# A change to a kernel

A Trainium2 kernel in raw Bass. Each change is traced through the code before it is run; then its result is given, and at the end why.

## The inputs

From the reference program:

~~~python
kernel_name = 'mk_adaln_d2_jaxref_r8_c3ef0d'
~~~

The reference program's inputs, by name, type and shape:

~~~text
L0_attn_x: float32 [8, 512, 128]
L0_attn_Wqkv: float32 [128, 384]
L0_attn_bqkv: float32 [384]
L0_attn_Wout: float32 [128, 128]
L0_attn_bout: float32 [128]
L0_ffn_w_gate: float32 [352, 128]
L0_ffn_w_up: float32 [352, 128]
L0_ffn_w_down: float32 [128, 352]
L0_c: float32 [8, 128]
L0_wmod: float32 [128, 768]
L1_attn_w_qkv: float32 [384, 128]
L1_attn_b_qkv: float32 [384]
L1_attn_w1_write: float32 [64, 128]
L1_attn_w2_write: float32 [64, 128]
L1_attn_w1_read: float32 [64, 128]
L1_attn_w2_read: float32 [64, 128]
L1_attn_w_out: float32 [128, 128]
L1_attn_b_out: float32 [128]
L1_attn_decay_logits: float32 [16]
L1_attn_bias_scale: float32 [16]
L1_ffn_w1_w: float32 [512, 128]
L1_ffn_w1_s: float32 [512]
L1_ffn_w2_w: float32 [512, 128]
L1_ffn_w2_s: float32 [512]
L1_ffn_h1_w: float32 [512, 512]
L1_ffn_h1_s: float32 [512]
L1_ffn_h2_w: float32 [512, 512]
L1_ffn_h2_s: float32 [512]
L1_ffn_w3_w: float32 [128, 512]
L1_ffn_w3_s: float32 [128]
L1_c: float32 [8, 128]
L1_wmod: float32 [128, 768]
~~~

## The kernel

This version passes the check below. Parts that the changes do not touch are left out, as marked.

~~~python
from contextlib import ExitStack
import concourse.bass as bass
import numpy as np
from concourse import mybir
F32 = mybir.dt.float32
F16 = mybir.dt.float16
BF16 = mybir.dt.bfloat16
I32 = mybir.dt.int32
ACT = mybir.ActivationFunctionType
ALU = mybir.AluOpType
AX = mybir.AxisListType
ds = bass.ds
P = 128
B, T, D = 8, 512, 128
NT = T // P
FF = 352
FB = FF // 16
HID = 512
NO = HID // P
H, DH = 16, 8
NL = 6
EPS = 1e-5
FP4_MAX = 6.0
BELOW_ONE = 1.0 - 2.0 ** -24
ROUND_HALF = 1.5 * 2.0 ** 22
PI = (0, 0, 0, 1, 1, 2)
PJ = (1, 2, 3, 2, 3, 3)
class Seq:
    def __init__(self, reg, s):
        self.reg, self.s = reg, s
    def __add__(self, n):
        return Seq(self.reg + n, self.s + n)
    def __sub__(self, n):
        return Seq(self.reg - n, self.s - n)
    def __mul__(self, n):
        return self.reg * n
class Count:
    def __init__(self, nc, ctx, name, turned=None, dma=False):
        self.sem, self.n, self.dma = ctx.enter_context(nc.semaphore(name)), 0, dma
        self.starts, self.ends = {}, {}
        if turned is not None:
            turned.append(self)
    def begin(self, b):
        self.s = b.s
        self.starts[b.s] = self.n
    def end(self):
        self.ends[self.s] = self.n
    def __call__(self, inst, n=1):
        inst.then_inc(self.sem, n)
        self.n += n
        return self, self.n
    def whole(self, b):
        return (self, self.ends[b.s]) if b.s in self.ends else None
    def part(self, b, k):
        return (self, self.starts[b.s] + k) if b.s in self.starts else None
    def zero(self):
        self.n = 0
        self.starts.clear()
        self.ends.clear()
def wait(eng, *marks):
    latest = {}
    for m in marks:
        if m is not None and m[1] > 0:
            latest[m[0]] = max(latest.get(m[0], 0), m[1])
    for c, n in latest.items():
        eng.wait_ge(c.sem, n)
def weave(main, side=(), every=1, steps=1):
    side = iter(side)
    for n, _ in enumerate(main):
        for _ in range((n + 1) * steps // every - n * steps // every):
            next(side, None)
    for _ in side:
        pass
def tiles(ap, n=NT):
    return ap.rearrange("p (t c) -> p t c", t=n)
def over(ap, n):
    return ap.rearrange("p (o c) -> p o c", o=1).to_broadcast([ap.shape[0], n, ap.shape[1]])
def each(ap, n):
    return ap.rearrange("p (c o) -> p c o", o=1).to_broadcast([ap.shape[0], ap.shape[1], n])
def build(nc, t, out, phases=4):
    pe, dve, act, pool, sp = nc.tensor, nc.vector, nc.scalar, nc.gpsimd, nc.sync
    ctx = ExitStack()
    with ctx:
        def sb(name, cols, dt=F32, rows=P, at=ctx):
            return at.enter_context(nc.sbuf_tensor(name, [rows, cols], dt))[:, :]
        bank = [ctx.enter_context(nc.psum_tensor(f"bank{i}", [P, 512], F32))[:, :] for i in range(8)]
        s_gate = ctx.enter_context(nc.semaphore("s_gate"))
        gates = [0]
        s_arrive = ctx.enter_context(nc.semaphore("s_arrive"))
        s_go = [(e, ctx.enter_context(nc.semaphore(f"s_go{i}"))) for i, e in enumerate((pe, dve, act, pool))]
        def turn(counts):
            for e, _ in s_go:
                e.drain().then_inc(s_arrive, 1)
            sp.wait_ge(s_arrive, len(s_go))
            for c in counts:
                if c.n and c.dma:
                    sp.wait_ge(c.sem, c.n)
            for c in counts:
                if c.n:
                    sp.sem_clear(c.sem)
                c.zero()
            sp.sem_clear(s_arrive)
            for e, go in s_go:
                sp.sem_inc(go, 1)
            for e, go in s_go:
                e.wait_ge(go, 1)
                e.sem_clear(go)
        def gate():
            gates[0] += 5
            for e in (pe, dve, act, pool, sp):
                e.drain().then_inc(s_gate, 1)
            for e in (pe, dve, act, pool, sp):
                e.wait_ge(s_gate, gates[0])
        X = sb("X", B * T)
        ident = sb("ident", P)
# ... lines 116 to 118 left out
        chan = {n: sb(n, B) for n in ("ca0", "sa0", "ca1", "sa1", "cb1", "sb1")}
        row = {n: sb(n, B * D) for n in ("ga1", "bg1", "gb1")}
# ... lines 121 to 125 left out
        with pre:
            LX = Count(nc, ctx, "LX")
            LW = Count(nc, ctx, "LW")
            G = Count(nc, ctx, "preG")
            V = Count(nc, ctx, "preV")
            A = Count(nc, ctx, "preA")
            M = Count(nc, ctx, "preM")
# ... lines 133 to 169 left out
            for l in range(2):
                for b in range(B):
                    k = 1 + (l * B + b) % 4
                    if (l * B + b) >= 4:
                        wait(pe, last[k])
                    mm = M(pe.matmul(bank[k], cs[l][:, b:b + 1].to_broadcast([P, P]), wmod[l][:, 2 * D:6 * D], start=True, stop=True))
                    wait(act, mm)
# ... lines 177 to 179 left out
            for l in range(2):
                mm = M(pe.matmul(bank[5][:, l * D:(l + 1) * D], bv[l].to_broadcast([P, P]), wo[l], start=True, stop=True))
            wait(dve, mm, last[k], last[1 + (k - 2) % 4], loaded)
            for l in range(2):
                v = V(dve.tensor_tensor(bvo[l], bank[5][:, l * D:(l + 1) * D], bout[l], ALU.add))
# ... lines 185 to 195 left out
            v = V(dve.tensor_tensor(tiles(row["gb1"], B), tiles(row["gb1"], B), over(w3s, B), ALU.mult))
            wait(sp, loaded, x_in)
            gate()
        def norm_steps(b, V, G, xh, free):
            Xb = X[:, ds(b * T, T)]
            for i in range(NT):
                v = V(dve.bn_stats(stats[:, i * 6:i * 6 + 6], Xb[:, i * D:(i + 1) * D]))
            yield
            wait(dve, v)
            for i in range(NT):
                v = V(dve.bn_aggr(mv[:, 2 * i:2 * i + 2], stats[:, i * 6:i * 6 + 6]))
            wait(dve, v)
            v = V(dve.tensor_scalar(ve, tiles(mv)[:, :, 1], EPS, None, ALU.add))
            wait(pool, v)
            g = G(pool.tensor_tensor(rstd, ve, neghalf[:, 0:NT], ALU.pow))
            yield
            yield
            wait(dve, g, *free)
            for i in range(NT):
                v = V(dve.tensor_scalar(xh[:, i * D:(i + 1) * D], Xb[:, i * D:(i + 1) * D], mv[:, 2 * i:2 * i + 1], rstd[:, i:i + 1], ALU.subtract, ALU.mult))
                if i % 2:
                    yield
            return v
        def norm_rows(*args):
            steps = norm_steps(*args)
            while True:
                try:
                    next(steps)
                except StopIteration as end:
                    return end.value
        def run_pairs(counts, first, body, last):
            first(Seq(0, 0))
            turn(counts)
            with nc.Fori(0, B // 2 - 1) as i:
                body(Seq(i * 2, 0))
                body(Seq(i * 2 + 1, 1))
                turn(counts)
            body(Seq(B - 2, 0))
            last(Seq(B - 1, 1))
        ph, turned = ExitStack(), []
        with ph:
            SCALE = float(D) ** -0.5
            VA, GA_, PA, AA = (Count(nc, ph, n, turned) for n in ("1VA", "1GA", "1PA", "1AA"))
            VB, GB_, PB, AB = (Count(nc, ph, n, turned) for n in ("1VB", "1GB", "1PB", "1AB"))
            LW = Count(nc, ph, "1LW")
# ... lines 241 to 246 left out
            E_ = [sb(f"E{i}", T, at=ph) for i in range(2)]
            PT = sb("PT", NT * T, at=ph)
# ... lines 249 to 255 left out
            gate()
            def stage_a(b):
                p = b.s % 2
                for c in (VA, GA_, PA, AA):
                    c.begin(b)
                v = norm_rows(b, VA, GA_, xh[p], [PA.whole(b - 2)])
                yield
                wait(pe, v, AA.whole(b - 1))
                for i in range(NT):
                    m = pe.transpose(psT[:, i * P:(i + 1) * P], xh[p][:, i * P:(i + 1) * P], ident)
                m = PA(m)
                yield
                wait(dve, m, PA.whole(b - 2))
                v = VA(dve.tensor_scalar(hT[p], psT, chan["ca0"][:, ds(b.reg, 1)], chan["sa0"][:, ds(b.reg, 1)], ALU.mult, ALU.add))
                yield
                wait(pe, v, VA.whole(b - 1), AA.whole(b - 1))
                mq = PA(pe.matmul(psQ, wqkv[:, 0:D], hT[p], start=True, stop=True))
                mk = PA(pe.matmul(psK, wqkv[:, D:2 * D], hT[p], start=True, stop=True))
                for i in range(NT):
                    m = pe.matmul(psT[:, i * P:(i + 1) * P], hT[p][:, i * P:(i + 1) * P], wqkv[:, 2 * D:3 * D], start=True, stop=True)
                    mv_ = PA(m)
                yield
                wait(dve, mq, PB.whole(b - 2))
                VA(dve.tensor_scalar(qT[p], psQ, bq[:, 0:1], SCALE, ALU.add, ALU.mult))
                wait(act, mk, PB.whole(b - 2))
                AA(act.activation(kT[p], psK, ACT.Identity, bias=bq[:, 1:2]))
                wait(act, mv_)
                AA(act.activation(v_[p], psT, ACT.Copy))
                for c in (VA, GA_, PA, AA):
                    c.end()
            def stage_b(b):
                p = b.s % 2
                for c in (VB, GB_, PB, AB):
# ... lines 289 to 296 left out
                def scores(a):
                    wait(pe, exp[a - 2] if a >= 2 else AB.whole(b - 1))
                    if a == 0:
                        wait(pe, VA.whole(b), AA.whole(b))
                    sm[a] = PB(pe.matmul(psS[a % 2], qT[p][:, a * P:(a + 1) * P], kT[p], start=True, stop=True))
                scores(0)
                for a in range(NT):
# ... lines 304 to 306 left out
                    if a == 0:
                        wait(dve, AB.whole(b - 1))
                    v = VB(dve.tensor_reduce(nm[:, a:a + 1], psS[a % 2], AX.X, ALU.max, negate=True))
                    wait(act, v)
# ... lines 311 to 343 left out
                yield
                wait(dve, m, rs, GB_.whole(b - 1))
                for a in range(NT):
                    v = VB(dve.scalar_tensor_tensor(Y[:, a * D:(a + 1) * D], psY[:, a * D:(a + 1) * D], rsum[:, a:a + 1], row["ga0"][:, ds(b * D, D)], ALU.mult, ALU.mult))
# ... lines 348 to 354 left out
            gate()
        def fp4(V, src, dst, n, tmps, free):
            amax, scale, inv, u, w = (x[:, 0:c] for x, c in zip(tmps, (n, n, n, n * 16, n * 16)))
            wait(dve, *free)
# ... lines 359 to 377 left out
        ph, turned = ExitStack(), []
        with ph:
            FP = 3 * P
            LW, VW, PW, AW = (Count(nc, ph, n) for n in ("2LW", "2VW", "2PW", "2AW"))
            VA, GA_, PA, AA = (Count(nc, ph, n, turned) for n in ("2VA", "2GA", "2PA", "2AA"))
            VB, GB_, PB, AB = (Count(nc, ph, n, turned) for n in ("2VB", "2GB", "2PB", "2AB"))
# ... lines 384 to 411 left out
            gate()
            def stage_a(b):
                p = b.s % 2
                for c in (VA, GA_, PA, AA):
                    c.begin(b)
                v = norm_rows(b, VA, GA_, xh[p], [PA.whole(b - 2)])
                yield
                wait(pool, v, VA.whole(b - 1))
                g = GA_(pool.tensor_tensor(tiles(hm), tiles(xh[p]), over(row["cb0"][:, ds(b * D, D)], NT), ALU.mult))
                yield
                wait(dve, g)
                v = VA(dve.tensor_tensor(tiles(hm), tiles(hm), over(row["sb0"][:, ds(b * D, D)], NT), ALU.add))
                wait(dve, v)
                v = fp4(VA, hm, xq, T // 16, tmps, [PA.whole(b - 1)])
                yield
                wait(pe, v, AA.whole(b - 1))
                for i in range(NT):
                    m = pe.transpose(psT[:, i * P:(i + 1) * P], xq[:, i * P:(i + 1) * P], ident)
                m = PA(m)
                wait(act, m, PA.whole(b - 2))
                a = AA(act.activation(xqT[p], psT, ACT.Copy))
                yield
                wait(pe, a, AA.whole(b - 1), VA.whole(b - 1))
                sil, prod = [], []
                for i in range(NT):
                    if i >= 2:
                        wait(pe, sil[i - 2], prod[i - 2])
                    mg = PA(pe.matmul(psG[i % 2][:, 0:FF], xqT[p][:, i * P:(i + 1) * P], wT["wg"][:, 0:FF], start=True, stop=True))
                    mu = PA(pe.matmul(psU[i % 2][:, 0:FF], xqT[p][:, i * P:(i + 1) * P], wT["wu"][:, 0:FF], start=True, stop=True))
                    wait(act, mg, prod[i - 2] if i >= 2 else VA.whole(b - 1))
                    sil.append(AA(act.activation(g_[i % 2], psG[i % 2][:, 0:FF], ACT.Silu)))
                    wait(dve, mu, sil[i], VB.whole(b - 2))
                    prod.append(VA(dve.tensor_tensor(h_[p][:, i * FP:i * FP + FF], psU[i % 2][:, 0:FF], g_[i % 2], ALU.mult)))
                    yield
                for c in (VA, GA_, PA, AA):
                    c.end()
            def stage_b(b):
                p = b.s % 2
                for c in (VB, GB_, PB, AB):
                    c.begin(b)
                Xb = X[:, ds(b * T, T)]
                ev, down = [], []
                for j in range(2):
                    v = fp4(VB, h_[p][:, j * 2 * FP:(j + 1) * 2 * FP], hq[:, j * 2 * FP:(j + 1) * 2 * FP], 2 * FP // 16, tmps, [VA.whole(b), PB.whole(b - 1)])
                    yield
                    for i in (2 * j, 2 * j + 1):
                        wait(pe, v, ev[i - 2] if i >= 2 else AB.whole(b - 1))
                        for k in range(3):
                            m = pe.transpose(psH[i % 2][:, k * P:(k + 1) * P], hq[:, i * FP + k * P:i * FP + (k + 1) * P], ident)
                        m = PB(m)
                        wait(act, m, down[i - 2] if i >= 2 else PB.whole(b - 1))
                        ev.append(AB(act.activation(hqT[i % 2], psH[i % 2][:, 0:FP], ACT.Copy)))
                        yield
                        wait(pe, ev[i])
                        if i == 0:
                            wait(pe, VB.whole(b - 1))
                        for k in range(3):
                            m = pe.matmul(psY[:, i * D:(i + 1) * D], hqT[i % 2][:, k * P:(k + 1) * P], wT["wd"][:, k * P:(k + 1) * P], start=k == 0, stop=k == 2)
                        down.append(PB(m))
                        yield
                wait(dve, down[3], GB_.whole(b - 1))
                v = VB(dve.tensor_tensor(tiles(Y), tiles(psY), over(row["gb0"][:, ds(b * D, D)], NT), ALU.mult))
                wait(pool, v)
                GB_(pool.tensor_tensor(Xb, Xb, Y, ALU.add))
                for c in (VB, GB_, PB, AB):
                    c.end()
# ... lines 478 to 483 left out
        ph, turned = ExitStack(), []
        with ph:
            SCALE = float(DH) ** -0.5
            HH, NR, KX = H // 2, NL * H, T * (NT - 1) // 2
            R1, R2 = 3 * DH, 3 * DH + 3 * NL
            LW, VW, GW, AW = (Count(nc, ph, n) for n in ("3LW", "3VW", "3GW", "3AW"))
            VA, GA_, PA, AA = (Count(nc, ph, n, turned) for n in ("3VA", "3GA", "3PA", "3AA"))
            VB, GB_, PB, AB = (Count(nc, ph, n, turned) for n in ("3VB", "3GB", "3PB", "3AB"))
            DW = Count(nc, ph, "3DW", turned, dma=True)
            DR = [Count(nc, ph, f"3DR{f}", turned, dma=True) for f in range(2)]
            scr = {n: nc.dram_tensor(f"scr_{n}", [2, k, r, w], F16, kind="Internal").ap()
# ... lines 495 to 502 left out
            VH = DH + 1
# ... lines 504 to 508 left out
            W = sb("W", H * P, at=ph)
            Dq, Dk = sb("Dq", T, rows=NR, at=ph), sb("Dk", KX, rows=NR, at=ph)
            QO = [sb(f"QO{f}", HH * T, F16, at=ph) for f in range(2)]
            KA = [sb(f"KA{f}", HH * KX, F16, at=ph) for f in range(2)]
            KB = [sb(f"KB{f}", HH * T, F16, at=ph) for f in range(2)]
            KC = [sb(f"KC{f}", HH * T, F16, at=ph) for f in range(2)]
            E_ = [sb(f"3E{i}", T, at=ph) for i in range(3)]
            PT = [sb(f"3PT{i}", NT * (NT + 1) // 2 * P, at=ph) for i in range(4)]
# ... lines 517 to 538 left out
            for a in range(1, NT):
                g = GW(pool.iota(Dk[:, off[a]:off[a + 1]], pattern=[[-1, P * a]], base=P * a, channel_multiplier=0, **flag))
            wait(act, ld)
            AW(act.activation(lg, lg, ACT.Sigmoid))
            a_ = AW(act.activation(lgc, lgc, ACT.Sigmoid))
# ... lines 544 to 562 left out
            gate()
            def stage_a(b, scored):
                p = b.s % 2
                for c in (VA, GA_, PA, AA, DW, *DR):
# ... lines 567 to 571 left out
                yield
                wait(pe, v, VA.whole(b - 1), AA.whole(b - 1))
                for i in range(NT):
                    m = pe.transpose(psA[:, i * P:(i + 1) * P], xh[:, i * P:(i + 1) * P], ident)
# ... lines 576 to 580 left out
                for j in range(2):
                    wait(pe, free)
                    m = PA(pe.matmul(psA, wqkv[:, j * D:(j + 1) * D], hT[:, 1:T + 1], start=True, stop=True))
                    yield
                    wait(dve, m, GA_.whole(b - 1))
                    free = VA(dve.tensor_scalar(x32[j], psA, bqk[:, j:j + 1], -SCALE if j == 0 else 1.0, ALU.add, ALU.mult))
                    yield
# ... lines 588 to 595 left out
                yield
                wait(act, m, scored.get((b.s - 2, "v")))
                free = AA(act.activation(vv[p][:, 0:NT * H * VH].rearrange("p (i h e) -> p i h e", i=NT, h=H)[:, :, :, 0:DH],
                                         psA.rearrange("p (i h e) -> p i h e", i=NT, h=H), ACT.Copy))
                vs = free
                mult = []
                for s in range(8):
# ... lines 603 to 608 left out
                    yield
                    wait(act, m, mult[s - 2] if s >= 2 else GA_.whole(b - 1))
                    free = AA(act.activation(cp[s % 2], psA[:, 0:4 * NR], ACT.Copy))
                    wait(pool, free)
                    mult.append(GA_(pool.tensor_tensor(M[:, s * 2 * NR:(s + 1) * 2 * NR], cp[s % 2][:, 0:2 * NR], cp[s % 2][:, 2 * NR:4 * NR], ALU.mult)))
                    if s == 1:
                        wait(sp, lo, vs, *(r.whole(b - 2) for r in DR))
                        DW(sp.dma_start(scr["std"][p].rearrange("k p t -> p k t"), rows_of(std, 4)), 16)
                        for r in range(1, NT):
# ... lines 618 to 634 left out
                for _ in range(3):
                    for out_, x_, y_ in ((nh, rn, rn), (nh, nh, n2)):
                        wait(pool, GA_(pool.tensor_tensor(out_, x_, y_, ALU.mult)))
                    wait(pool, GA_(pool.tensor_scalar(nh, nh, -0.5, 1.5, ALU.mult, ALU.add)))
                    g = GA_(pool.tensor_tensor(rn, rn, nh, ALU.mult))
                    wait(pool, g)
# ... lines 641 to 645 left out
                for j in range(2):
# ... lines 647 to 655 left out
                    yield
                    wait(dve, a, GA_.whole(b - 1))
                    if j == 0:
                        for r in range(1, NT):
# ... lines 660 to 670 left out
                def fetch(f, what):
                    by_head = lambda x, k: x[p][k].rearrange("(d h) t -> d h t", h=H)[:, f * HH:(f + 1) * HH, :]
                    for dst, n, r0, rows, kinds in what:
                        for k, kind in enumerate(kinds):
                            last = DR[f](sp.dma_start(dst[f][r0 + k * rows:r0 + (k + 1) * rows, :].rearrange("p (h t) -> p h t", h=HH), by_head(scr[n], kind)), 16)
                    return last
                for_qk = ((QO, "std", 0, DH, (0, 0, 1)), (KA, "kx", 0, DH, (0, 1, 0)), (KB, "std", 0, DH, (2, 3, 2)))
                for_lines = ((QO, "dq", R1, NL, (0, 0, 1)), (QO, "raw", R2, NL, (0, 0, 1)),
                             (KA, "dk", R1, NL, (0, 1, 0)), (KC, "raw", R2, NL, (2, 3, 2)))
                wait(sp, d, scored.get((b.s - 1, 0)))
                fetch(0, for_qk)
                wait(sp, g, free)
# ... lines 683 to 695 left out
            NU = len(units)
            blocks = [(a, k) for u in units for a in u for k in range(a + 1)]
            first_of = [sum(a + 1 for v in units[:x] for a in v) for x in range(NU)]
            def stage_b(bs, scored):
                exp, tr, ev, sc_, fin, inc, tw, av = ({} for _ in range(8))
                last = {}
                mark = last.get
                def at(g):
                    return bs[g // H], g % H
                def places(u):
                    return [(a, i * P) for i, a in enumerate(units[u % NU])]
                def width(u):
                    return sum(a + 1 for a in units[u % NU]) * P
                def scores(u):
                    b, h = at(u // NU)
                    f, hh = divmod(h, HH)
                    wait(pe, exp.get(u - 3))
                    if hh == 0 and u % NU == 0:
                        wait(pe, ready[b.s, f] if b.s else None)
                    ps = psS[u % 3]
                    for a, c in places(u):
# ... lines 717 to 725 left out
                def incidences(g):
                    b, h = at(g)
                    f, hh = divmod(h, HH)
                    wait(pe, mark("psI"))
                    if hh == 0:
                        wait(pe, ready[b.s, f] if b.s else None)
                    for a in range(NT):
                        c = hh * T + a * P
                        m = pe.matmul(psI[:, a * P:(a + 1) * P], QO[f][:, c:c + P], KC[f][:, c:c + P], start=True, stop=True)
                    inc[g] = PB(m)
                def weigh(g):
                    h = g % H
                    wait(dve, inc[g])
                    tw[g] = last["psI"] = VB(dve.tensor_tensor(tiles(tW[g % 2]), tiles(psI), over(W[:, h * P:(h + 1) * P], NT), ALU.mult))
                def softmax(u):
# ... lines 741 to 744 left out
                    for a, c in places(u):
                        if a:
                            wait(dve, fin.get(u - NU))
                            low[a] = VB(dve.tensor_reduce(mo[:, a:a + 1], ps[:, c:c + P * a], AX.X, ALU.min))
                    wait(dve, exp.get(u - 3))
                    for a, c in places(u):
                        wait(dve, low.get(a))
                        own = ps[:, c + P * a:c + P * (a + 1)]
                        n = NT * (u // NU % 2) + a
                        fin[u] = VB(dve.tensor_tensor_reduce(out=own, in0=own, in1=tW[g % 2][:, a * P:(a + 1) * P], scale=1.0,
                                                             scalar=mo[:, a:a + 1] if a else 1e30, op0=ALU.add, op1=ALU.min, accum_out=nm[:, n:n + 1]))
                    wait(act, fin[u], tr.get(u - 3))
                    for a, c in places(u):
                        n = NT * (u // NU % 2) + a
                        exp[u] = AB(act.activation(E_[u % 3][:, c:c + P * (a + 1)], ps[:, c:c + P * (a + 1)], ACT.Exp, bias=nm[:, n:n + 1], scale=-1.0))
                def turn_exp(u):
                    wait(pe, exp[u], ev.get(u - 2))
                    for c in range(0, width(u), P):
                        m = pe.transpose(psP[u % 2][:, c:c + P], E_[u % 3][:, c:c + P], ident)
                    tr[u] = PB(m)
                def keep_exp(u):
                    g, c = u // NU, first_of[u % NU] * P
                    wait(act, tr[u], av.get(g - 4))
                    ev[u] = AB(act.activation(PT[g % 4][:, c:c + width(u)], psP[u % 2][:, 0:width(u)], ACT.Copy))
                def values(g, k):
                    b = at(g)[0]
                    if k == 0:
                        wait(pe, ev[NU * (g + 1) + NU - 1], AA.whole(b), mark("psO") if g % 4 == 0 else None)
                    for a0, a1 in ((k, 2), (max(k, 2), NT)):
                        if a0 < a1:
                            n = blocks.index((a0, k))
                            step = 1 if a0 < 2 else 3
                            for x in (g, g + 1):
                                h = x % H
                                r, c = 32 * (h % 4), (k * H + h) * VH
                                m = pe.matmul(psO[r:r + 32, a0 * P:a1 * P], vv[b.s % 2][:, c:c + 32],
                                              tiles(PT[x % 4], len(blocks))[:, n:n + (a1 - a0 - 1) * step + 1:step, :],
                                              start=k == a0 == 0, stop=k == a1 - 1, skip_group_check=True)
                    if k == NT - 1:
                        av[g] = av[g + 1] = scored[b.s, "v"] = PB(m)
                def gather(g):
                    wait(act, av[g], mark("oS"))
                    last["psO"] = AB(act.activation(oS, psO, ACT.Copy))
                def turn_out(g):
                    wait(pe, mark("psO"), mark("psI"))
                    for i in range(NT):
                        m = pe.transpose(psI[:, i * P:(i + 1) * P], oS[:, i * P:(i + 1) * P], ident)
                    last["oS"] = PB(m)
                def normalise(g):
                    g4 = g % H // 4
                    pv = psI.rearrange("p (i j e) -> p i j e", i=NT, j=4)
                    rv = rs.rearrange("p (i j o) -> p i j o", i=NT, j=4)
                    wait(dve, mark("oS"))
                    v = VB(dve.reciprocal(rv, pv[:, :, :, DH:DH + 1]))
                    wait(dve, v, mark("O"))
                    last["psI"] = last["normed"] = VB(dve.tensor_tensor(O.rearrange("p (i j e) -> p i j e", i=NT, j=H)[:, :, 4 * g4:4 * g4 + 4, :],
                                                      pv[:, :, :, 0:DH], rv.to_broadcast([P, NT, 4, DH]), ALU.mult))
                def turn_rows(b):
                    wait(pe, mark("normed"), mark("psI"))
                    for i in range(NT):
                        m = pe.transpose(psI[:, i * P:(i + 1) * P], O[:, i * P:(i + 1) * P], ident)
                    last["O"] = PB(m)
                def keep_rows(b):
                    wait(act, mark("O"), mark("oT"))
                    last["psI"] = last["rows"] = AB(act.activation(oT, psI, ACT.Copy))
                def project(b):
                    wait(pe, mark("rows"), mark("psI"))
                    for i in range(NT):
                        m = pe.matmul(psI[:, i * D:(i + 1) * D], oT[:, i * P:(i + 1) * P], wo, start=True, stop=True)
                    last["oT"] = PB(m)
                def residual(b):
                    wait(dve, mark("oT"), mark("Y"))
                    last["psI"] = v = VB(dve.tensor_tensor(tiles(Y), tiles(psI), over(row["ga1"][:, ds(b * D, D)], NT), ALU.mult))
                    Xb = X[:, ds(b * T, T)]
                    wait(pool, v, biased[b.s])
                    last["Y"] = GB_(pool.tensor_tensor(Xb, Xb, Y, ALU.add))
                biased = {}
                def bias(b):
                    Xb = X[:, ds(b * T, T)]
                    wait(pool, VA.whole(b))
                    biased[b.s] = GB_(pool.tensor_tensor(tiles(Xb), tiles(Xb), over(row["bg1"][:, ds(b * D, D)], NT), ALU.add))
                then = {}
                after = lambda u, f, *args: then.setdefault(u, []).append((f, args))
                for g in range(1, H * len(bs), 2):
                    u = NU * g
                    for k, n in enumerate(PV):
                        after(u + n, values, g - 1, k)
                    if g % 4 == 3:
                        for n, f in ((7, gather), (8, turn_out), (9, normalise)):
                            after(u + n, f, g)
                    if g % H == H - 1:
                        for n, f in ((11, turn_rows), (12, keep_rows), (14, project), (15, residual)):
                            after(u + n, f, at(g)[0])
                total = NU * H * len(bs)
                scores(0)
                scores(1)
                incidences(0)
                weigh(0)
                for u in range(max(then) + 1):
                    g, x = divmod(u, NU)
                    if u % (NU * H) == 0 and u < total:
                        bias(at(g)[0])
                    if 0 < u <= total:
                        turn_exp(u - 1)
                    if u + 2 < total:
                        scores(u + 2)
                    more = u < total - NU
                    if x == 1 and more:
                        incidences(g + 1)
                    if u < total:
                        softmax(u)
                        if x == 2 and more:
                            weigh(g + 1)
                    yield
                    if 0 < u <= total:
                        keep_exp(u - 1)
                    for f, args in then.get(u, ()):
                        f(*args)
                    yield
            PV = (4, 5, 6, 6)
            def attend(bs, more):
                scored = {}
                for c in (VB, GB_, PB, AB):
                    c.begin(bs[0])
                side = (x for b in (bs if more else bs[:-1]) for x in stage_a(b + 1, scored))
                weave(stage_b(bs, scored), side, 3, 2)
                turn(turned)
            if phases >= 3:
                for _ in stage_a(Seq(0, 0), {}):
                    pass
                turn(turned)
                with nc.Fori(0, B // 2 - 1) as i:
                    attend([Seq(i * 2, 0), Seq(i * 2 + 1, 1)], True)
                attend([Seq(B - 2, 0), Seq(B - 1, 1)], False)
                gate()
        ph, turned = ExitStack(), []
        with ph:
            LW = Count(nc, ph, "4LW")
            VA, GA_, PA = (Count(nc, ph, n, turned) for n in ("4VA", "4GA", "4PA"))
            VB, GB_, PB, AB = (Count(nc, ph, n, turned) for n in ("4VB", "4GB", "4PB", "4AB"))
            w1, w2 = sb("ww1", HID, at=ph), sb("ww2", HID, at=ph)
            h1, h2 = sb("wh1", NO * HID, at=ph), sb("wh2", NO * HID, at=ph)
            w3 = sb("ww3", NO * D, at=ph)
            sc = {n: sb(n, NO, at=ph) for n in ("w1s", "w2s", "h1s", "h2s")}
            xh = [sb(f"4xh{i}", T, at=ph) for i in range(2)]
            hT = [sb(f"4hT{i}", T, at=ph) for i in range(2)]
            g_ = [sb(f"4g{i}", T, at=ph) for i in range(2)]
            A0, A1, A2 = (sb(f"act{i}", NO * T, at=ph) for i in range(3))
            Y = sb("4Y", T, at=ph)
            psT, psY, ps = bank[0], bank[1], bank[2:8]
            LW(sp.dma_start(w1, t["w1"]), 16)
            LW(sp.dma_start(w2, t["w2"]), 16)
            LW(act.dma_start(tiles(h1), t["h1"].rearrange("(k p) o -> p k o", p=P)), 16)
            LW(act.dma_start(tiles(h2), t["h2"].rearrange("(k p) o -> p k o", p=P)), 16)
            ld = LW(sp.dma_start(tiles(w3), t["w3"].rearrange("(k p) o -> p k o", p=P)), 16)
            for n in sc:
                ld = LW(sp.dma_start(sc[n], t[n]), 16)
            wait(sp, ld)
            gate()
            def stage_a(b):
                p = b.s % 2
                for c in (VA, GA_, PA):
                    c.begin(b)
                v = norm_rows(b, VA, GA_, xh[p], [PA.whole(b - 2)])
                yield
                wait(pe, v, VA.whole(b - 1))
                for i in range(NT):
                    m = pe.transpose(psT[:, i * P:(i + 1) * P], xh[p][:, i * P:(i + 1) * P], ident)
                m = PA(m)
                yield
                wait(dve, m, PB.whole(b - 2))
                VA(dve.tensor_scalar(hT[p], psT, chan["cb1"][:, ds(b.reg, 1)], chan["sb1"][:, ds(b.reg, 1)], ALU.mult, ALU.add))
                for c in (VA, GA_, PA):
                    c.end()
            def stage_b(b):
                p = b.s % 2
                for c in (VB, GB_, PB, AB):
                    c.begin(b)
                Xb = X[:, ds(b * T, T)]
                wait(pe, VA.whole(b), AB.whole(b - 1), VB.whole(b - 1))
                sil, prod = [], []
                for o in range(NO):
                    if o >= 3:
                        wait(pe, sil[o - 3], prod[o - 3])
                    m1 = PB(pe.matmul(ps[o % 3], w1[:, o * P:(o + 1) * P], hT[p], start=True, stop=True))
                    m2 = PB(pe.matmul(ps[3 + o % 3], w2[:, o * P:(o + 1) * P], hT[p], start=True, stop=True))
                    wait(act, m1, prod[o - 2] if o >= 2 else VB.whole(b - 1))
                    sil.append(AB(act.activation(g_[o % 2], ps[o % 3], ACT.Silu, scale=sc["w1s"][:, o:o + 1])))
                    wait(dve, m2, sil[o], PB.whole(b - 1))
                    prod.append(VB(dve.scalar_tensor_tensor(A0[:, o * T:(o + 1) * T], ps[3 + o % 3], sc["w2s"][:, o:o + 1], g_[o % 2], ALU.mult, ALU.mult)))
                    yield
                src, ready = A0, [prod[3]]
                n = 0
                done = [sil[2], sil[3]]
                for w, scale, dst in ((h1, "h1s", A1), (h2, "h2s", A2)):
                    gel = []
                    for o in range(NO):
                        if o == 0:
                            wait(pe, *ready, *done)
                        if n >= 6:
                            wait(pe, freed[n - 6])
                        for k in range(NO):
                            m = pe.matmul(ps[n % 6], w[:, k * HID + o * P:k * HID + (o + 1) * P], src[:, k * T:(k + 1) * T], start=k == 0, stop=k == NO - 1)
                        m = PB(m)
                        wait(act, m, PB.whole(b - 1))
                        gel.append(AB(act.activation(dst[:, o * T:(o + 1) * T], ps[n % 6], ACT.Gelu, scale=sc[scale][:, o:o + 1])))
                        if w is h1:
                            freed = gel
                        else:
                            freed = freed + gel[-1:]
                        n += 1
                        yield
                    src, ready, done = dst, [gel[-1]], []
                wait(pe, gel[-1])
                for a in range(NT):
                    for k in range(NO):
                        m = pe.matmul(psY[:, a * D:(a + 1) * D], A2[:, k * T + a * P:k * T + (a + 1) * P], w3[:, k * D:(k + 1) * D], start=k == 0, stop=k == NO - 1)
                m = PB(m)
                yield
                wait(dve, m, GB_.whole(b - 1))
                v = VB(dve.tensor_tensor(tiles(Y), tiles(psY), over(row["gb1"][:, ds(b * D, D)], NT), ALU.mult))
                wait(pool, v)
                GB_(pool.tensor_tensor(Xb, Xb, Y, ALU.add))
                for c in (VB, GB_, PB, AB):
                    c.end()
            if phases >= 4:
                run_pairs(turned, lambda b: weave(stage_a(b)),
                          lambda b: weave(stage_b(b), stage_a(b + 1)),
                          lambda b: weave(stage_b(b)))
                gate()
        S = Count(nc, ctx, "store")
        for b in range(B):
            s = S(sp.dma_start(out[b].rearrange("(t p) c -> p t c", p=P), tiles(X[:, b * T:(b + 1) * T])), 16)
        wait(sp, s)
_OUT = (B, T, D)
def kernel(**inputs):
    import concourse.bacc as bacc
    from concourse.bass_utils import run_bass_kernel_spmd
    g = {k: np.asarray(v) for k, v in inputs.items()}
    by_dim = lambda w: w.reshape(H, DH, D).transpose(1, 0, 2).reshape(D, D).T
    w = g["L1_attn_w_qkv"]
    qkv1 = np.concatenate([by_dim(w[0:D]), by_dim(w[D:2 * D]), w[2 * D:].T], 1)
    rI, rJ = (2, 3, 1, 0, 2, 0), (3, 1, 2, 3, 0, 1)
    pick = lambda w, idx: w.reshape(H, 4, D)[:, list(idx), :].transpose(1, 0, 2).reshape(NL * H, D).T
    lines = np.concatenate([pick(g["L1_attn_w1_write"], PI), pick(g["L1_attn_w1_write"], PJ),
                            pick(g["L1_attn_w2_write"], PJ), pick(g["L1_attn_w2_write"], PI),
                            pick(g["L1_attn_w1_read"], rI), pick(g["L1_attn_w1_read"], rJ),
                            pick(g["L1_attn_w2_read"], rJ), pick(g["L1_attn_w2_read"], rI)], 1)
    arrays = {
        "x": g["L0_attn_x"],
        "cT0": g["L0_c"].T, "cT1": g["L1_c"].T, "wmod0": g["L0_wmod"], "wmod1": g["L1_wmod"],
        "bout0": g["L0_attn_bout"], "bout1": g["L1_attn_b_out"],
        "bv0": g["L0_attn_bqkv"][2 * D:].reshape(D, 1), "bv1": g["L1_attn_b_qkv"][2 * D:].reshape(D, 1),
        "wo0": g["L0_attn_Wout"], "wo1": g["L1_attn_w_out"].T,
        "w3s": g["L1_ffn_w3_s"],
        "wg": g["L0_ffn_w_gate"], "wu": g["L0_ffn_w_up"], "wd": g["L0_ffn_w_down"],
        "w1": g["L1_ffn_w1_w"].T, "w2": g["L1_ffn_w2_w"].T, "h1": g["L1_ffn_h1_w"].T, "h2": g["L1_ffn_h2_w"].T, "w3": g["L1_ffn_w3_w"].T,
        "w1s": g["L1_ffn_w1_s"].reshape(NO, P).T, "w2s": g["L1_ffn_w2_s"].reshape(NO, P).T, "h1s": g["L1_ffn_h1_s"].reshape(NO, P).T, "h2s": g["L1_ffn_h2_s"].reshape(NO, P).T,
        "wqkv1": qkv1, "bqk1": np.stack([g["L1_attn_b_qkv"][j * D:(j + 1) * D].reshape(H, DH).T.reshape(D) for j in range(2)], 1),
        "wl": lines, "lg": g["L1_attn_decay_logits"], "bs": g["L1_attn_bias_scale"],
        "lgc": np.tile(g["L1_attn_decay_logits"], NL).reshape(-1, 1), "bsc": np.tile(g["L1_attn_bias_scale"], NL).reshape(-1, 1),
        "wqkv0": g["L0_attn_Wqkv"], "bqk0": g["L0_attn_bqkv"][:2 * D].reshape(2, D).T,
    }
    nc = bacc.Bacc("TRN2", target_bir_lowering=False, num_devices=1)
    arrays = {f"in_{k}": np.ascontiguousarray(v) for k, v in arrays.items()}
    t = {k[3:]: nc.dram_tensor(k, v.shape, mybir.dt.from_np(v.dtype), kind="ExternalInput").ap() for k, v in arrays.items()}
    out = nc.dram_tensor("out", _OUT, F32, kind="ExternalOutput").ap()
    build(nc, t, out)
    r = run_bass_kernel_spmd(nc, [arrays], core_ids=[0])
    return r.results[0]["out"]
~~~

## The check

Each version is built for the chip and then run in the instruction-level simulator with its race detector on. The run must end, and the outputs must be finite and agree with the reference within bounds. A version can fail by a data race, a semaphore race, a deadlock, NaN or inf, wrong values, a read of memory that it has not written, or a refusal by the build. The simulator fills memory that was never written with NaN and refuses most reads of bytes that still belong to an earlier tile. The race detector takes semaphore waits and drains, with what follows from them, as order. Queue order serves between TensorE's matmuls and transposes, except in the row-tile case below; on another engine it does not order a compute instruction's write after an earlier compute instruction's read, whatever the distance. It also counts as data races, when nothing orders them, two engines on one PSUM bank and 32-partition quadrant, reads included; two matmuls from different row tiles of one tiling mode into one bank and quadrant; and two Pool instructions in which different Q7 cores both read or both write the same 16 partitions, the cores being counted from each operand's start partition. A wait on an engine's compute instruction covers its earlier compute instructions. Most reads of SBUF or PSUM bytes last written under another tensor's name are refused, padding included.

## Change 1, to the kernel above

~~~diff
--- before.py
+++ after.py
@@ -879,103 +879,148 @@
                 gate()
         ph, turned = ExitStack(), []
         with ph:
-            LW = Count(nc, ph, "4LW")
-            VA, GA_, PA = (Count(nc, ph, n, turned) for n in ("4VA", "4GA", "4PA"))
+            LW, VW = Count(nc, ph, "4LW"), Count(nc, ph, "4VW")
+            VA, GA_, PA, AA = (Count(nc, ph, n, turned) for n in ("4VA", "4GA", "4PA", "4AA"))
             VB, GB_, PB, AB = (Count(nc, ph, n, turned) for n in ("4VB", "4GB", "4PB", "4AB"))
-            w1, w2 = sb("ww1", HID, at=ph), sb("ww2", HID, at=ph)
-            h1, h2 = sb("wh1", NO * HID, at=ph), sb("wh2", NO * HID, at=ph)
-            w3 = sb("ww3", NO * D, at=ph)
+            DO = Count(nc, ph, "4DO", turned, dma=True)
+            width = {"w1": HID, "w2": HID, "h1": NO * HID, "h2": NO * HID, "w3": NO * D}
+            wt = {n: [sb(f"{n}_{x}", c, F16, at=ph) for x in range(2)] for n, c in width.items()}
             sc = {n: sb(n, NO, at=ph) for n in ("w1s", "w2s", "h1s", "h2s")}
-            xh = [sb(f"4xh{i}", T, at=ph) for i in range(2)]
-            hT = [sb(f"4hT{i}", T, at=ph) for i in range(2)]
-            g_ = [sb(f"4g{i}", T, at=ph) for i in range(2)]
-            A0, A1, A2 = (sb(f"act{i}", NO * T, at=ph) for i in range(3))
+            xh = sb("4xh", T, at=ph)
+            h32 = [sb(f"h32{i}", T, at=ph) for i in range(2)]
+            hT = [[sb(f"4hT{i}{x}", T, F16, at=ph) for x in range(2)] for i in range(2)]
+            act_ = [[[sb(f"act{i}{l}{x}", NO * T, F16, at=ph) for x in range(2)] for l in range(2)] for i in range(2)]
+            g_ = [sb(f"4g{i}", T, at=ph) for i in range(3)]
+            f32_ = [sb(f"4f{i}", T, at=ph) for i in range(3)]
             Y = sb("4Y", T, at=ph)
             psT, psY, ps = bank[0], bank[1], bank[2:8]
-            LW(sp.dma_start(w1, t["w1"]), 16)
-            LW(sp.dma_start(w2, t["w2"]), 16)
-            LW(act.dma_start(tiles(h1), t["h1"].rearrange("(k p) o -> p k o", p=P)), 16)
-            LW(act.dma_start(tiles(h2), t["h2"].rearrange("(k p) o -> p k o", p=P)), 16)
-            ld = LW(sp.dma_start(tiles(w3), t["w3"].rearrange("(k p) o -> p k o", p=P)), 16)
-            for n in sc:
-                ld = LW(sp.dma_start(sc[n], t[n]), 16)
-            wait(sp, ld)
-            gate()
-            def stage_a(b):
+            stage = ExitStack()
+            with stage:
+                w32 = {n: sb(f"{n}_32", c, at=stage) for n, c in width.items()}
+                got = {}
+                for n in ("w1", "w2"):
+                    got[n] = LW(sp.dma_start(w32[n], t[n]), 16)
+                for n in sc:
+                    LW(sp.dma_start(sc[n], t[n]), 16)
+                for n in ("h1", "h2", "w3"):
+                    got[n] = LW(sp.dma_start(tiles(w32[n]), t[n].rearrange("(k p) o -> p k o", p=P)), 16)
+                for n in ("w1", "w2", "h1", "h2", "w3"):
+                    wait(act, got["w3"])
+                    a = VW(act.activation(wt[n][0], w32[n], ACT.Copy))
+                    wait(dve, a)
+                    v = VW(dve.tensor_tensor(wt[n][1], w32[n], wt[n][0], ALU.subtract))
+                gate()
+            def stage_a(b, used):
                 p = b.s % 2
-                for c in (VA, GA_, PA):
+                for c in (VA, GA_, PA, AA):
                     c.begin(b)
-                v = norm_rows(b, VA, GA_, xh[p], [PA.whole(b - 2)])
-                yield
+                if b.s >= 2:
+                    while p not in used:
+                        yield
+                v = yield from norm_steps(b, VA, GA_, xh, [PA.whole(b - 1)])
                 wait(pe, v, VA.whole(b - 1))
                 for i in range(NT):
-                    m = pe.transpose(psT[:, i * P:(i + 1) * P], xh[p][:, i * P:(i + 1) * P], ident)
+                    m = pe.transpose(psT[:, i * P:(i + 1) * P], xh[:, i * P:(i + 1) * P], ident)
                 m = PA(m)
                 yield
-                wait(dve, m, PB.whole(b - 2))
-                VA(dve.tensor_scalar(hT[p], psT, chan["cb1"][:, ds(b.reg, 1)], chan["sb1"][:, ds(b.reg, 1)], ALU.mult, ALU.add))
-                for c in (VA, GA_, PA):
+                wait(dve, m)
+                v = VA(dve.tensor_scalar(h32[p], psT, chan["cb1"][:, ds(b.reg, 1)], chan["sb1"][:, ds(b.reg, 1)], ALU.mult, ALU.add))
+                yield
+                wait(act, v, used.get(p))
+                a = AA(act.activation(hT[p][0], h32[p], ACT.Copy))
+                yield
+                wait(dve, a)
+                VA(dve.tensor_tensor(hT[p][1], h32[p], hT[p][0], ALU.subtract))
+                for c in (VA, GA_, PA, AA):
                     c.end()
-            def stage_b(b):
-                p = b.s % 2
-                for c in (VB, GB_, PB, AB):
-                    c.begin(b)
-                Xb = X[:, ds(b * T, T)]
-                wait(pe, VA.whole(b), AB.whole(b - 1), VB.whole(b - 1))
-                sil, prod = [], []
-                for o in range(NO):
-                    if o >= 3:
-                        wait(pe, sil[o - 3], prod[o - 3])
-                    m1 = PB(pe.matmul(ps[o % 3], w1[:, o * P:(o + 1) * P], hT[p], start=True, stop=True))
-                    m2 = PB(pe.matmul(ps[3 + o % 3], w2[:, o * P:(o + 1) * P], hT[p], start=True, stop=True))
-                    wait(act, m1, prod[o - 2] if o >= 2 else VB.whole(b - 1))
-                    sil.append(AB(act.activation(g_[o % 2], ps[o % 3], ACT.Silu, scale=sc["w1s"][:, o:o + 1])))
-                    wait(dve, m2, sil[o], PB.whole(b - 1))
-                    prod.append(VB(dve.scalar_tensor_tensor(A0[:, o * T:(o + 1) * T], ps[3 + o % 3], sc["w2s"][:, o:o + 1], g_[o % 2], ALU.mult, ALU.mult)))
-                    yield
-                src, ready = A0, [prod[3]]
-                n = 0
-                done = [sil[2], sil[3]]
-                for w, scale, dst in ((h1, "h1s", A1), (h2, "h2s", A2)):
-                    gel = []
+            def stage_b(bs, used):
+                last = {}
+                mark = last.get
+                ready = {}
+                n_ps, n_f = [0], [0]
+                def passes(out, pairs, then=True):
+                    todo = [(l[x], r[y]) for l, r in pairs for x, y in ((0, 0), (1, 0), (0, 1))]
+                    for n, (l, r) in enumerate(todo):
+                        m = pe.matmul(out, l, r, start=n == 0, stop=n == len(todo) - 1)
+                    return m
+                def split(make, eng, hi, lo, buf):
+                    f = n_f[0] % len(f32_)
+                    n_f[0] += 1
+                    wait(eng, mark(("f", f)))
+                    v = make(f32_[f])
+                    wait(act, v, mark(buf))
+                    a = AB(act.activation(hi, f32_[f], ACT.Copy))
+                    wait(dve, a, v)
+                    last["f", f] = VB(dve.tensor_tensor(lo, f32_[f], hi, ALU.subtract))
+                    return last["f", f]
+                def column(w, k, o, n=HID):
+                    return [x[:, k * n + o * P:k * n + (o + 1) * P] for x in w]
+                def rows(x, k, at=0, n=T):
+                    return [y[:, k * T + at:k * T + at + n] for y in x]
+                for s, b in enumerate(bs):
                     for o in range(NO):
-                        if o == 0:
-                            wait(pe, *ready, *done)
-                        if n >= 6:
-                            wait(pe, freed[n - 6])
-                        for k in range(NO):
-                            m = pe.matmul(ps[n % 6], w[:, k * HID + o * P:k * HID + (o + 1) * P], src[:, k * T:(k + 1) * T], start=k == 0, stop=k == NO - 1)
-                        m = PB(m)
-                        wait(act, m, PB.whole(b - 1))
-                        gel.append(AB(act.activation(dst[:, o * T:(o + 1) * T], ps[n % 6], ACT.Gelu, scale=sc[scale][:, o:o + 1])))
-                        if w is h1:
-                            freed = gel
-                        else:
-                            freed = freed + gel[-1:]
-                        n += 1
+                        q1, q2 = n_ps[0] % 6, (n_ps[0] + 1) % 6
+                        n_ps[0] += 2
+                        wait(pe, mark(q1), AA.whole(b), VA.whole(b))
+                        m1 = PB(passes(ps[q1], [(column(wt["w1"], 0, o), hT[s])]))
+                        wait(pe, mark(q2))
+                        m2 = used[s] = PB(passes(ps[q2], [(column(wt["w2"], 0, o), hT[s])]))
+                        i = (s * NO + o) % 3
+                        wait(act, m1, mark(("g", i)))
+                        last[q1] = AB(act.activation(g_[i], ps[q1], ACT.Silu, scale=sc["w1s"][:, o:o + 1]))
+                        def gated(out):
+                            wait(dve, m2, last[q1])
+                            last[q2] = last["g", i] = VB(dve.scalar_tensor_tensor(out, ps[q2], sc["w2s"][:, o:o + 1], g_[i], ALU.mult, ALU.mult))
+                            return last[q2]
+                        ready[s, 0] = split(gated, dve, *(x[:, o * T:(o + 1) * T] for x in act_[s][0]), ("act", s, 0))
                         yield
-                    src, ready, done = dst, [gel[-1]], []
-                wait(pe, gel[-1])
-                for a in range(NT):
-                    for k in range(NO):
-                        m = pe.matmul(psY[:, a * D:(a + 1) * D], A2[:, k * T + a * P:k * T + (a + 1) * P], w3[:, k * D:(k + 1) * D], start=k == 0, stop=k == NO - 1)
-                m = PB(m)
-                yield
-                wait(dve, m, GB_.whole(b - 1))
-                v = VB(dve.tensor_tensor(tiles(Y), tiles(psY), over(row["gb1"][:, ds(b * D, D)], NT), ALU.mult))
-                wait(pool, v)
-                GB_(pool.tensor_tensor(Xb, Xb, Y, ALU.add))
-                for c in (VB, GB_, PB, AB):
-                    c.end()
+                for l, (w, scale) in enumerate((("h1", "h1s"), ("h2", "h2s"))):
+                    src, dst = l, 1 - l
+                    for s, b in enumerate(bs):
+                        for o in range(NO):
+                            q = n_ps[0] % 6
+                            n_ps[0] += 1
+                            wait(pe, mark(q), ready[s, src])
+                            m = last["act", s, src] = PB(passes(ps[q], [(column(wt[w], k, o), rows(act_[s][src], k)) for k in range(NO)]))
+                            def gelu(out):
+                                wait(act, m)
+                                last[q] = AB(act.activation(out, ps[q], ACT.Gelu, scale=sc[scale][:, o:o + 1]))
+                                return last[q]
+                            new = split(gelu, act, *(x[:, o * T:(o + 1) * T] for x in act_[s][dst]), ("act", s, dst))
+                            yield
+                        ready[s, dst] = new
+                for s, b in enumerate(bs):
+                    wait(pe, ready[s, 0], mark("Y"))
+                    for a in range(NT):
+                        m = passes(psY[:, a * D:(a + 1) * D], [(rows(act_[s][0], k, a * P, P), [x[:, k * D:(k + 1) * D] for x in wt["w3"]]) for k in range(NO)])
+                    m = PB(m)
+                    yield
+                    wait(dve, m, mark("X"))
+                    last["Y"] = VB(dve.tensor_tensor(tiles(Y), tiles(psY), over(row["gb1"][:, ds(b * D, D)], NT), ALU.mult))
+                    Xb = X[:, ds(b * T, T)]
+                    wait(pool, last["Y"])
+                    last["X"] = GB_(pool.tensor_tensor(Xb, Xb, Y, ALU.add))
+                    wait(sp, last["X"])
+                    DO(sp.dma_start(out[ds(b.reg, 1)].rearrange("o (t p) c -> p (o t) c", p=P), tiles(Xb)), 16)
+                    yield
+            def feed(bs, more):
+                used = {}
+                side = (x for b in (bs if more else ()) for x in stage_a(b + 2, used))
+                weave(stage_b(bs, used), side)
+                turn(turned)
             if phases >= 4:
-                run_pairs(turned, lambda b: weave(stage_a(b)),
-                          lambda b: weave(stage_b(b), stage_a(b + 1)),
-                          lambda b: weave(stage_b(b)))
-                gate()
-        S = Count(nc, ctx, "store")
-        for b in range(B):
-            s = S(sp.dma_start(out[b].rearrange("(t p) c -> p t c", p=P), tiles(X[:, b * T:(b + 1) * T])), 16)
-        wait(sp, s)
+                for b in range(2):
+                    for _ in stage_a(Seq(b, b), {}):
+                        pass
+                turn(turned)
+                with nc.Fori(0, B // 2 - 1) as i:
+                    feed([Seq(i * 2, 0), Seq(i * 2 + 1, 1)], True)
+                feed([Seq(B - 2, 0), Seq(B - 1, 1)], False)
+            else:
+                S = Count(nc, ph, "store")
+                for b in range(B):
+                    x = S(sp.dma_start(out[b].rearrange("(t p) c -> p t c", p=P), tiles(X[:, b * T:(b + 1) * T])), 16)
+                wait(sp, x)
 _OUT = (B, T, D)
 def kernel(**inputs):
     import concourse.bacc as bacc
~~~

### Trace

1. The diff, in order.
- Semaphores: `VW` ("4VW"), `AA` ("4AA") and `DO` ("4DO", DMA, turned) are new.
- Weights: each of w1, w2, h1, h2, w3 becomes a pair of F16 tensors `wt[n][0..1]`, made from F32 copies `w32` in an inner `stage` stack.
- Buffers: one `xh`, two `h32`, 2x2 `hT` F16, 2x2x2 `act_` F16, three `g_`, three `f32_`, one `Y`. Banks are unchanged: `psT` 0, `psY` 1, `ps` 2 to 7.
- The load hunk adds a conversion loop on ScalarE and VectorE, then `gate()`.
- `stage_a(b, used)` uses `norm_steps`, writes `h32`, then `hT` hi and lo.
- `stage_b(bs, used)` handles two batches, with `passes`, `split` and per-batch stores through `DO`.
- `feed` replaces `run_pairs`. The final store loop survives only in the `else`.

2. Loads. All nine go on the sp queue to `LW`: w1, w2, four scales, h1, h2, w3. Values run 16, 32, then to 96, 112, 128 and 144, and `got["w3"]` is (LW, 144). Could a partial count pass `wait(act, got["w3"])`? 144 is the sum of all nine DMAs, so reaching it needs every one. The Trainium skill's DMA page warns that two DMAs in flight on one semaphore can fill a smaller count; here only the full total is awaited, so the sources and scales have landed.

3. Conversion loop, counts by hand. Per weight: `a = VW(act.activation(wt[n][0], w32[n], ACT.Copy))`, `wait(dve, a)`, `v = VW(dve.tensor_tensor(wt[n][1], w32[n], wt[n][0], ALU.subtract))`. Both engines increment the one semaphore `VW`. The marks are a1=1, v1=2, a2=3, v2=4, a3=5, v3=6, a4=7, v4=8, a5=9, v5=10.
ScalarE's only wait in the loop is `wait(act, got["w3"])`. Nothing makes it await v1, so a1 to a5 may all finish before or after any v.

4. Question: which increments can meet each VectorE wait? Trip 1, VW>=1: only a1 can, since v1 follows the wait. Trip 2, VW>=3: v1 has been issued but not awaited. The three increments may be a1, a2, v1 or a1, a2, a3. Both are possible, for a3 and v1 are unordered. The middle trip, VW>=5, can be met by a1 to a3 with v1, v2, by a1 to a4 with v1, or by a1 to a5. Trip 5, VW>=9, needs all five a's and all four v's, so that one is unique.

5. Does the data still come out right? Reaching 3 with only v1 possible from VectorE needs two a's, and ScalarE completes in order, so a2 is done; likewise a3 at 5 and a4 at 7. The bytes are therefore sound. But the waits for 3, 5 and 7 are waits that different increments can meet, and the check counts that as a fault in itself. No line in the loop closes it: there is no `wait(act, v)`, and `gate()` comes only after all five trips.

6. Lifetimes of `w32`. They are released after `gate()`, and no later sb() in the phase takes their space. Weights are 22 KiB as F16 pairs and 22 KiB as F32; the activations, about 56 KiB, leave the phase near 100 KiB besides X and the rows. This is far from 208 KiB.

7. `stage_a` beside `stage_b`. `used[0]` is set at o=0, while o=1..3 still read `hT[0]`. Is the gate too early? Under `weave`, side step 1 does bn_stats, 2 the pow, 3 is empty, 4 and 5 write `xh`, 6 transposes, 7 writes `h32`, and 8 executes `wait(act, v, used.get(p))`. By main step 4 `used[0]` is the o=3 matmul, so step 8 takes the final mark. `stage_a(3)` starts at side step 9, after main step 8 fixed `used[1]`. The hi write is thus ordered, and the lo write follows through `wait(dve, a)`.

8. Single `xh`, `mv`, `rstd`. For s=3, `PA.whole(b - 1)` covers the transposes of s=2. The `mv` reads are followed by PE's wait on v and VectorE's wait on m, so the next bn_aggr is ordered. For s=2 the previous use lies behind `turn`.

9. `split`. Buffer f is rewritten after `wait(eng, mark(("f", f)))`, the lo subtraction, which itself awaited the ScalarE copy, so both readers of `f32_[f]` are covered. `act_[s][0]` is overwritten at l=1 after `mark(buf)`, which is the o=3 matmul of l=0 for that s. `ready[s, x]` is a VB mark that follows each hi copy through `wait(dve, a, v)`. The slot for `g_` is released by `last["g", i]`.

10. Banks. Gating uses 16 slots (q1, q2 from 0 to 15 mod 6), then l=0 starts at q=4. Each PE group awaits `mark(q)`, the last reader of that bank. `psY` awaits `mark("Y")`. Accumulation groups in bank 1 run one after another, so a later start clears bits of groups already finished. F16 operands with F32 PSUM output are legal on TensorE.

11. Stores. `wait(sp, last["X"])` orders the residual before the DMA, and `turn` waits for all of `DO` before clearing; nothing rewrites X[b] afterwards. The DRAM rearrangement merges o (size 1, step T*D) with t (step P*D), which is regular. AB, VB, PB and GB each have one incrementing engine, unlike `VW`.

12. Weighing. Every wait names an earlier-emitted instruction, so no cycle appears, and the data hazards traced are closed. The remaining fault is `VW`, shared by two engines with intermediate waits at 3, 5 and 7, and met in phase 4's weight preparation before `stage_a` or `stage_b` runs. A semaphore race is forecast, though the values themselves should be correct.

Verdict before the run: it fails with a semaphore race (chance of passing: 10 in 100).

### Result

The version failed with a semaphore race.

~~~text
SemaphoreRace: DVE (I-8507) waits for semaphore $149 4VW >= 3, which can be met by Activation (I-8505) (incremented it to 2), Activation (I-8509) (incremented it to 3) and also by Activation (I-8505) (incremented it to 2), DVE (I-8503) (incremented it to 6): on hardware the wait may pass after either.
~~~

## Trying a fix

Step 4 found this fault: trip 2's VectorE subtraction I-8507 awaits `4VW` >= 3, and ScalarE's I-8505 with either its I-8509 or trip 1's VectorE I-8503 can supply that count. The conversions need a count that ScalarE alone increments.

~~~diff
--- before.py
+++ after.py
@@ -880,5 +880,5 @@
         ph, turned = ExitStack(), []
         with ph:
-            LW, VW = Count(nc, ph, "4LW"), Count(nc, ph, "4VW")
+            LW, VW, AW = (Count(nc, ph, n) for n in ("4LW", "4VW", "4AW"))
             VA, GA_, PA, AA = (Count(nc, ph, n, turned) for n in ("4VA", "4GA", "4PA", "4AA"))
             VB, GB_, PB, AB = (Count(nc, ph, n, turned) for n in ("4VB", "4GB", "4PB", "4AB"))
@@ -907,5 +907,5 @@
                 for n in ("w1", "w2", "h1", "h2", "w3"):
                     wait(act, got["w3"])
-                    a = VW(act.activation(wt[n][0], w32[n], ACT.Copy))
+                    a = AW(act.activation(wt[n][0], w32[n], ACT.Copy))
                     wait(dve, a)
                     v = VW(dve.tensor_tensor(wt[n][1], w32[n], wt[n][0], ALU.subtract))
~~~

The VectorE waits become `4AW` >= 1 to 5, each met only by ScalarE's in-order copies; `4VW` is never awaited, and `gate()` drains both engines before the weights are read. One more semaphore is taken and no SBUF. The run stopped before `stage_a` and `stage_b`, so a bank, buffer or value fault there could still appear; their waits recount as closed, as in steps 7 to 11. Chance of passing: 85 in 100.

The patched version passed the check.

The run confirms the patch for the check, and steps 7 to 11 hid no further fault that the check finds; the patched version was not run on a chip. The patch cures the fault for the check: each wait now counts copies alone. It adds no wait, so ScalarE may still run ahead of VectorE; it gives up only one more semaphore. No other printed count of phase 4 shows the slip.

## Why change 1 failed

The rule is the check's, stated in its message: a wait must not be one that different increments can meet. Before the change this phase converted no weights; one wait for the full load count and `gate()` served.

On the count alone a chip is not harmed (not run). At trip k's wait VectorE has issued at most k-1 subtractions, so 2k-1 needs k copies, and the Trainium skill gives ScalarE a strict FIFO queue.

On a chip. Only the checker objects to this; by the code and the pages no harm to the result on a chip follows (not run).

The trace in hindsight. The forecast of a semaphore race was right, and by the real cause. Step 4 decided it, by listing "a1, a2, v1 or a1, a2, a3" for VW>=3.

One clause is too wide: step 3 says that a1 to a5 "may all finish before or after any v", but by the counting of step 5 the k-th copy is done before the k-th subtraction starts, so only later copies are unordered against an earlier subtraction. The finding does not rest on it.

Recounted, these hold: nine loads give 144; the marks run 1 to 10; the weights are 22 KiB in each form and the activations 56 KiB; 16 gating slots leave q=4. The patched version leaves the lines of steps 7 to 11 as they were and passes, so the check finds no fault in those lines. Step 5's claim that the values stay sound with the shared count was not run on its own.

To carry over. When one semaphore counts instructions of two engines, list which increments can reach each awaited threshold if one engine runs ahead. Where more than one set can, order the extra increments after the wait or after the increments that it counts, or give each engine its own count.
